# A change to a kernel

A Trainium2 kernel in Tile for eight cores. Each change is traced through the code before it is run; then its result is given, and at the end why.

## The inputs

From the reference program:

~~~python
kernel_name = 'mk_adaln_d1_jaxref_r8_88c12a'
_drawn_inputs = setup_float32
def setup_float32(seed: int=0):
    np.random.seed(seed)
    _w = jnp.asarray
    def _L0_attn_setup():
        import math
        import jax, jax.numpy as jnp
        import numpy as np
        B, T, D = (2, 256, 256)
        NH, NKV = (32, 8)
        HD = D // NH
        key = jax.random.key(0)
        kx, kq, kk, kv, ko = jax.random.split(key, 5)
        s = 1.0 / math.sqrt(D)
        return {'x': jax.random.normal(kx, (B, T, D), dtype=jnp.float32), 'wq': jax.random.normal(kq, (D, NH * HD), dtype=jnp.float32) * s, 'wk': jax.random.normal(kk, (D, NKV * HD), dtype=jnp.float32) * s, 'wv': jax.random.normal(kv, (D, NKV * HD), dtype=jnp.float32) * s, 'wo': jax.random.normal(ko, (NH * HD, D), dtype=jnp.float32) * s}
    _L0_attn_in = _L0_attn_setup()
    def _L0_ffn_setup():
        import jax, jax.numpy as jnp
        import numpy as np
        TOP_K = 4
        key = jax.random.key(0)
        ks = jax.random.split(key, 8)
        B, S, D, E, H, HS = (2, 256, 256, 16, 128, 512)
        scaled = lambda k, shape, fan: jax.random.normal(k, shape, jnp.float32) * fan ** (-0.5)
        return {'x': jax.random.normal(ks[0], (B, S, D), jnp.float32), 'w_router': scaled(ks[1], (D, E), D), 'we1': scaled(ks[2], (E, D, H), D), 'we3': scaled(ks[3], (E, D, H), D), 'we2': scaled(ks[4], (E, H, D), H), 'ws1': scaled(ks[5], (D, HS), D), 'ws3': scaled(ks[6], (D, HS), D), 'ws2': scaled(ks[7], (HS, D), HS)}
    _L0_ffn_in = _L0_ffn_setup()
    _L0_c = _w((lambda *s: np.random.randn(*s).astype(np.float32) * 0.05)(2, 256))
    _L0_wmod = _w((lambda *s: np.random.randn(*s).astype(np.float32) * 0.05)(256, 6 * 256) * 256 ** (-0.5))
    _d = {'L0_attn_x': _L0_attn_in['x'], 'L0_attn_wq': _L0_attn_in['wq'], 'L0_attn_wk': _L0_attn_in['wk'], 'L0_attn_wv': _L0_attn_in['wv'], 'L0_attn_wo': _L0_attn_in['wo'], 'L0_ffn_w_router': _L0_ffn_in['w_router'], 'L0_ffn_we1': _L0_ffn_in['we1'], 'L0_ffn_we3': _L0_ffn_in['we3'], 'L0_ffn_we2': _L0_ffn_in['we2'], 'L0_ffn_ws1': _L0_ffn_in['ws1'], 'L0_ffn_ws3': _L0_ffn_in['ws3'], 'L0_ffn_ws2': _L0_ffn_in['ws2'], 'L0_c': _L0_c, 'L0_wmod': _L0_wmod}
    _x0 = _d['L0_attn_x']
    _d['L0_attn_x'] = jax.random.normal(jax.random.fold_in(jax.random.key(0), 1), (2, 1024, 256), dtype=_x0.dtype)
    del _x0
    return _d
def setup_float32(seed=0):
    import zlib
    import numpy as np
    out = dict(_drawn_inputs(seed))
    spreads = {}
    factors = {}
    for name, (base, spread) in spreads.items():
        noise = np.random.default_rng([zlib.crc32(name.encode()), seed]).standard_normal(out[name].shape)
        drawn = base * np.exp(spread * noise) if base else spread * noise
        out[name] = jnp.asarray(drawn.astype(out[name].dtype))
    for name, factor in factors.items():
        out[name] = (out[name] * factor).astype(out[name].dtype)
    return out
def setup_inputs():
    return {k: jnp.asarray(v).astype(jnp.bfloat16) for k, v in setup_float32(0).items()}
~~~

## The kernel

This version passes the check below.

~~~python
import concourse.bass as bass
from concourse import mybir
from concourse.libnrt import (
    PhysicalAddress,
    get_dma_mask_from_physical,
    logical_to_physical_core_id,
)
BF = mybir.dt.bfloat16
F32 = mybir.dt.float32
ACT = mybir.ActivationFunctionType
ALU = mybir.AluOpType
AX = mybir.AxisListType
ENG = mybir.EngineType
ALL8 = ("core_a", "core_b", "hbm")
QUAD = ("core_b", "hbm")
EPS = 1e-5
def input_shard_spec():
    return {
        "L0_attn_x": ("core_a", None, None),
        "L0_c": ("core_a", None),
        "L0_attn_wq": (None, QUAD),
        "L0_attn_wk": (None, QUAD),
        "L0_attn_wv": (None, QUAD),
    }
def core_plan(arm):
    me = arm.logical
    base = me - me % 8
    phys = [
        logical_to_physical_core_id(base + r, arm.node_id_4, trn_type="TRN2")
        for r in range(8)
    ]
    masks = [get_dma_mask_from_physical(phys[me % 8], p) for p in phys]
    return me % 8, phys, masks
def pick(mask, n, taken=0):
    free = [e for e in range(16) if (mask & ~taken) >> e & 1]
    assert len(free) >= n
    return sum(1 << e for e in free[:n])
CHUNKS = [[(0, 1), (2, 3)], [(4, 5)], [(6, 7)]]
def kernel(tc, ins, outs):
    nc = tc.nc
    x_d = ins["L0_attn_x"]
    out_d = outs[0]
    V, S, G, T, SY = nc.vector, nc.scalar, nc.gpsimd, nc.tensor, nc.sync
    n_of = [sum(32 * len(g) for g in c) for c in CHUNKS]
    where = {}
    for ci, c in enumerate(CHUNKS):
        off = 0
        for g in c:
            for qi in g:
                where[qi] = (ci, g, off)
            off += 32 * len(g)
    pid = SY.partition_id()
    rq = pid % 4
    with (
        tc.sbuf_pool(name="const", bufs=1) as cp,
        tc.sbuf_pool(name="work", bufs=2) as wp,
        tc.psum_pool(name="ps_s", bufs=2) as ps_s,
        tc.psum_pool(name="ps_o", bufs=1) as ps_o,
        tc.psum_pool(name="ps_m", bufs=3) as ps_m,
    ):
        yall = [cp.tile([n, 4, 64], BF, name=f"yall{i}") for i, n in enumerate(n_of)]
        gath = [cp.tile([n, 8, 256], BF, name=f"gath{i}") for i, n in enumerate(n_of)]
        def mt(shape, dt, name):
            return ps_m.tile(shape, dt, name=name, tag="m")
        xsb = cp.tile([128, 8, 256], BF, name="xsb")
        xt = x_d[0].rearrange("(t p) d -> p t d", p=128)
        ccol = cp.tile([128, 2], BF, name="ccol")
        wqr = cp.tile([128, 2, 64], BF, name="wqr")
        wkr = cp.tile([128, 2, 16], BF, name="wkr")
        wv = cp.tile([128, 2, 16], BF, name="wv")
        wmod = cp.tile([128, 2, 1536], BF, name="wmod")
        wmv = ins["L0_wmod"].rearrange("(p k) c -> p k c", k=2)
        warm = cp.tile([1, 2], F32, name="warm")
        SY.dma_start(out=xsb[:, 0:1, :], in_=xt[:, 0:1, :])
        S.dma_start(out=ccol[:], in_=ins["L0_c"].rearrange("o (p k) -> (o p) k", k=2))
        S.dma_start(out=wqr[:], in_=ins["L0_attn_wq"].rearrange("(p k) c -> p k c", k=2))
        SY.dma_start(out=wmod[:, :, 0:512], in_=wmv[:, :, 0:512])
        SY.dma_start(out=wkr[:], in_=ins["L0_attn_wk"].rearrange("(p k) c -> p k c", k=2))
        SY.dma_start(out=xsb[:, 1:2, :], in_=xt[:, 1:2, :])
        SY.dma_start(out=wv[:], in_=ins["L0_attn_wv"].rearrange("(p k) c -> p k c", k=2))
        SY.dma_start(out=xsb[:, 2:4, :], in_=xt[:, 2:4, :])
        SY.dma_start(out=xsb[:, 4:8, :], in_=xt[:, 4:8, :])
        wo = cp.tile([128, 2, 256], BF, name="wo")
        wr = cp.tile([128, 2, 2, 16], BF, name="wr")
        w1 = cp.tile([128, 16, 2, 128], BF, name="w1")
        w3 = cp.tile([128, 16, 2, 128], BF, name="w3")
        w2 = cp.tile([128, 16, 256], BF, name="w2")
        s1 = cp.tile([128, 2, 512], BF, name="s1")
        s3 = cp.tile([128, 2, 512], BF, name="s3")
        s2 = cp.tile([128, 4, 256], BF, name="s2")
        SY.dma_start(out=wmod[:, :, 512:1536], in_=wmv[:, :, 512:1536])
        SY.dma_start(out=wo[:], in_=ins["L0_attn_wo"].rearrange("(p k) c -> p k c", k=2))
        for h in range(2):
            SY.dma_start(out=wr[:, :, h, :], in_=ins["L0_ffn_w_router"].rearrange("(p k) c -> p k c", k=2))
        SY.dma_start(out=s1[:], in_=ins["L0_ffn_ws1"].rearrange("(p k) c -> p k c", k=2))
        SY.dma_start(out=s3[:], in_=ins["L0_ffn_ws3"].rearrange("(p k) c -> p k c", k=2))
        xres = []
        for ci, c in enumerate(CHUNKS):
            t = cp.tile([n_of[ci], 256], BF, name=f"xres{ci}")
            off = 0
            for g in c:
                L = 32 * len(g)
                xv = x_d[0, 128 * g[0] : 128 * g[0] + 4 * L, :].rearrange("(r i) d -> r i d", r=4)
                SY.dma_start(out=t[off : off + L, :], in_=xv[bass.ds(rq, 1), :, :].rearrange("o i d -> (o i) d"))
                off += L
            xres.append(t)
        SY.dma_start(out=w1[:], in_=ins["L0_ffn_we1"].rearrange("e (p k) h -> p e k h", k=2))
        SY.dma_start(out=w3[:], in_=ins["L0_ffn_we3"].rearrange("e (p k) h -> p e k h", k=2))
        SY.dma_start(out=s2[:], in_=ins["L0_ffn_ws2"].rearrange("(e p) d -> p e d", p=128))
        SY.dma_start(out=w2[:], in_=ins["L0_ffn_we2"].rearrange("e p d -> p e d"))
        identf = cp.tile([128, 128], F32, name="identf")
        ident = cp.tile([128, 128], BF, name="ident")
        idle = cp.tile([128, 512], BF, name="idle")
        V.memset(idle[:], 0.0)
        mhalf = cp.tile([128, 2], F32, name="mhalf")
        V.memset(mhalf[:], -0.5)
        wqp = cp.tile([128, 2, 2, 128], BF, name="wqp")
        wkp = cp.tile([128, 2, 128], BF, name="wkp")
        V.memset(wqp[:], 0.0)
        V.memset(wkp[:], 0.0)
        vaug = cp.tile([128, 8, 2, 32], BF, name="vaug")
        V.memset(vaug[:], 0.0)
        V.memset(vaug[:, :, :, 8:9], 1.0)
        G.memset(identf[:], 1.0)
        G.affine_select(out=identf[:], in_=identf[:], pattern=[[-1, 128]], compare_op=ALU.is_equal, fill=0.0, base=0, channel_multiplier=1)
        V.tensor_copy(ident[:], identf[:])
        fold = cp.tile([128, 2, 9], BF, name="fold")
        iw = ident[:].rearrange("p (t g z) -> p t g z", g=2, z=32)
        for t in range(2):
            for sg, z0 in ((1.0, 0), (-1.0, 16)):
                for kk in range(2):
                    qd = wqp[:, kk].rearrange("p j (g t z) -> p t j g z", g=2, t=2)[:, t, :, :, z0 : z0 + 8]
                    qs = wqr[:, kk, :].rearrange("p (g t j d) -> p t j g d", g=2, t=2, j=2)[:, t]
                    V.tensor_scalar_mul(qd, qs, sg)
                kd = wkp[:].rearrange("p k (g t z) -> p t k g z", g=2, t=2)[:, t, :, :, z0 : z0 + 8]
                V.tensor_scalar_mul(kd, wkr[:].rearrange("p k (g d) -> p k g d", g=2), sg)
        msk = cp.tile([128, 2], F32, name="msk")
        iz = identf[:].rearrange("p (g t z) -> p t g z", g=2, t=2)
        for t in range(2):
            V.reduce_sum(msk[:, t : t + 1], iz[:, t], axis=AX.XY)
        th_c = cp.tile([128, 2], F32, name="th_c")
        sc = cp.tile([128, 2], F32, name="sc")
        sch = cp.tile([128, 2], F32, name="sch")
        sc_hi = cp.tile([128, 2], BF, name="sc_hi")
        sc_lo = cp.tile([128, 2], BF, name="sc_lo")
        S.activation(th_c[:], ccol[:], ACT.Tanh, scale=0.5)
        V.scalar_tensor_tensor(sc[:], th_c[:], 1.0, ccol[:], op0=ALU.add, op1=ALU.mult)
        V.tensor_scalar_mul(sch[:], sc[:], 0.5)
        V.tensor_copy(sc_hi[:], sch[:])
        def vecs(secs, name):
            mvp = mt([128, 4], F32, "mvp")
            for m, sec in enumerate(secs):
                wsec = wmod[:, :, 256 * sec : 256 * sec + 256].rearrange("p k (c l) -> p k l c", l=2)
                for l in range(2):
                    for k in range(2):
                        T.matmul(mvp[:, 2 * m + l : 2 * m + l + 1], lhsT=wsec[:, k, l, :], rhs=sc_hi[:, k : k + 1], start=(k == 0), stop=(k == 1))
            mv = cp.tile([128, 4], F32, name=name)
            V.tensor_copy(mv[:, 0:2], mvp[:, 0:2])
            V.tensor_scalar_add(mv[:, 2:4], mvp[:, 2:4], 1.0)
            return mv
        schb = cp.tile([128, 2, 2, 128], BF, name="schb")
        def gate(sec, name):
            gp = mt([128, 256], F32, "gp")
            n = 0
            for part in range(2):
                for k in range(2):
                    T.matmul(gp[:], lhsT=schb[:, part, k, :], rhs=wmod[:, k, 256 * sec : 256 * sec + 256], start=(n == 0), stop=(n == 3))
                    n += 1
            mag = wp.tile([128, 256], F32, name="mag")
            sg = wp.tile([128, 256], F32, name="sg")
            o = cp.tile([128, 256], F32, name=name)
            S.activation(mag[:], gp[:], ACT.Abs, scale=2.0)
            V.tensor_scalar(sg[:], gp[:], 0.0, 0.5, op0=ALU.is_ge, op1=ALU.subtract)
            V.scalar_tensor_tensor(o[:], mag[:], 0.5, sg[:], op0=ALU.max, op1=ALU.mult)
            return o
        qt = cp.tile([128, 2, 1024], BF, name="qt")
        kt = cp.tile([128, 2, 1024], BF, name="kt")
        blocks = [(0,), (1,), (2, 3), (4, 5), (6, 7)]
        stq = cp.tile([128, 5], F32, name="stq")
        stk = cp.tile([128, 5], F32, name="stk")
        def pre(bi):
            tiles = blocks[bi]
            L = len(tiles)
            t0, n = tiles[0], 128 * L
            tok = slice(128 * t0, 128 * t0 + n)
            mvs = wp.tile([128, 2, 2], F32, name="mvs")
            for i, t in enumerate(tiles):
                st = wp.tile([128, 6], F32, name="st")
                V.bn_stats(st[:], xsb[:, t, :])
                V.bn_aggr(mvs[:, i, :], st[:])
            ve = wp.tile([128, 2], F32, name="ve")
            rstd = wp.tile([128, 2], F32, name="rstd")
            V.tensor_scalar_add(ve[:, :L], mvs[:, :L, 1], EPS)
            G.tensor_tensor(rstd[:, :L], ve[:, :L], mhalf[:, :L], op=ALU.pow)
            xn = wp.tile([128, 2, 256], BF, name="xn")
            for i, t in enumerate(tiles):
                V.tensor_scalar(xn[:, i, :], xsb[:, t, :], mvs[:, i, 0:1], rstd[:, i : i + 1], op0=ALU.subtract, op1=ALU.mult)
            yield
            hp = mt([128, 2, 256], BF, "hp")
            for i in range(L):
                xv = xn[:, i, :].rearrange("p (c k) -> p k c", k=2)
                for k in range(2):
                    T.transpose(hp[:, k, 128 * i : 128 * i + 128], xv[:, k, :], ident[:])
            ht = wp.tile([128, 2, 256], BF, name="ht")
            for k in range(2):
                if bi < 2 and k == 0:
                    S.activation(ht[:, k, :n], hp[:, k, :n], ACT.Identity, bias=mva[:, k : k + 1], scale=mva[:, 2 + k : 3 + k])
                else:
                    V.tensor_scalar(ht[:, k, :n], hp[:, k, :n], mva[:, 2 + k : 3 + k], mva[:, k : k + 1], op0=ALU.mult, op1=ALU.add)
            yield
            kp = mt([128, 256], F32, "kp")
            for k in range(2):
                T.matmul(kp[:, :n], lhsT=wkp[:, k, :], rhs=ht[:, k, :n], start=(k == 0), stop=(k == 1))
            S.activation(kt[:, 1, tok], kp[:, :n], ACT.Copy, scale=msk[:, 1:2])
            V.tensor_scalar(kt[:, 0, tok], kp[:, :n], msk[:, 0:1], -1.0e30, op0=ALU.mult, op1=ALU.max, accum_out=stk[:, bi : bi + 1])
            qp = mt([128, 2, 256], F32, "qp")
            for j in range(2):
                for k in range(2):
                    T.matmul(qp[:, j, :n], lhsT=wqp[:, k, j, :], rhs=ht[:, k, :n], start=(k == 0), stop=(k == 1))
            V.tensor_scalar(qt[:, :, tok], qp[:, :, :n], 0.0, -1.0e30, op0=ALU.add, op1=ALU.max, accum_out=stq[:, bi : bi + 1])
            vp = mt([128, 2, 2, 8], F32, "vp")
            for i in range(L):
                for k in range(2):
                    T.matmul(vp[:, i, :, :], lhsT=ht[:, k, 128 * i : 128 * i + 128], rhs=wv[:, k, :], start=(k == 0), stop=(k == 1))
            V.tensor_copy(vaug[:, t0 : t0 + L, :, 0:8], vp[:, :L])
            yield
        scale = 0.5 * 8.0 ** -0.5
        def spin(out):
            T.matmul(out, lhsT=idle[:, :128], rhs=idle[:], start=True, stop=True)
        def scores(qi, c, fill):
            sp = ps_s.tile([128, 2, 512], F32, name="sp")
            if fill:
                spin(sp[:, 0, :])
            for t in range(2):
                for g in range(2):
                    T.matmul(
                        sp[:, g, 256 * t : 256 * t + 256].rearrange("p (j q) -> p j q", j=2), lhsT=kt[64 * g : 64 * g + 64, t, 128 * c : 128 * c + 128],
                        rhs=qt[64 * g : 64 * g + 64, :, 128 * qi : 128 * qi + 128], start=True, stop=True)
            p = wp.tile([128, 2, 512], BF, name="p", bufs=6)
            S.activation(p[:], sp[:], ACT.Exp, scale=scale)
            if c == qi:
                pv = p[:].rearrange("p g (j q) -> p (g j) q", q=128)
                G.affine_select(out=pv, in_=pv, pattern=[[0, 8], [1, 128]], compare_op=ALU.is_ge, fill=0.0, base=0, channel_multiplier=-1)
            return p
        def values(op, qi, c, p):
            for g in range(2):
                o = 32 * (2 * (c % 2) + g)
                T.matmul(
                    op[o : o + 32, :], lhsT=vaug[:, c, g, :], rhs=p[:, g, :],
                    start=(c < 2), stop=(c + 2 > qi), skip_group_check=True)
        ybuf = {}
        def finish_q(op, qi):
            rows = 128 if qi else 64
            osb = wp.tile([128, 512], BF, name="osb")
            V.tensor_copy(osb[:rows, :], op[:rows, :])
            return osb, rows
        def make_y(osb, rows, qi):
            tp = mt([128, 4, 2, 9], F32, "tp")
            for j in range(4):
                T.matmul(tp[:, j, :, :], lhsT=osb[:rows, 128 * j : 128 * j + 128], rhs=fold[:rows, :, :], start=True, stop=True)
            ci, grp, off = where[qi]
            i = grp.index(qi)
            if i == 0:
                ybuf[grp] = wp.tile([128, 2, 64], BF, name="y")
            y = ybuf[grp]
            rec = wp.tile([128, 4, 2, 1], F32, name="rec")
            V.reciprocal(rec[:], tp[:, :, :, 8:9])
            yv = y[:, i, :].rearrange("p (g j d) -> p j g d", g=2, j=4)
            for g in range(2):
                V.tensor_tensor(yv[:, :, g, :], tp[:, :, g, 0:8], rec[:, :, g, :].broadcast_to([128, 4, 8]), op=ALU.mult)
            return i == len(grp) - 1
        def send_y(cc, sem, grp):
            ci, _, off = where[grp[0]]
            y = ybuf[grp]
            L = 32 * len(grp)
            for arm in tc.SwitchCoreId([ENG.Pool], n=256):
                rank, phys, masks = core_plan(arm)
                b4, s = rank - rank % 4, rank % 4
                taken, trs = 0, []
                for r in range(4):
                    m = pick(masks[b4 + r], 4, taken)
                    taken |= m
                    pa = PhysicalAddress.from_phys(phys[b4 + r])
                    lo = L * r % 128
                    trs.append(bass.RemoteDMATransfer(
                        dma_engine_mask=m,
                        srcs=[y[lo : lo + L, L * r // 128, :]],
                        dsts=[bass.Dst(yall[ci][off : off + L, s, :], rid=pa.rid, pnc=pa.pnc, write_sem=sem.sem)],
                    ))
                cc.remote_dma_fused(trs)
        folds = {}
        def ffn(cc, ci):
            n = n_of[ci]
            W = 128 // n
            yield
            yield
            cc.wait_inc(ysem[ci], 16 * len(CHUNKS[ci]), acquire=[yall[ci][:]])
            yield
            ytp = mt([128, 2, n], BF, "ytp")
            yv = yall[ci][:].rearrange("p s e -> p (s e)").rearrange("p (c k) -> p k c", k=2)
            for k in range(2):
                T.transpose(ytp[:, k, :], yv[:, k, :], ident[:n, :n])
            yt = wp.tile([128, 2, n], BF, name="yt")
            V.tensor_copy(yt[:], ytp[:])
            yield
            ap = mt([n, 256], F32, "ap")
            for k in range(2):
                T.matmul(ap[:], lhsT=yt[:, k, :], rhs=wo[:, k, :], start=(k == 0), stop=(k == 1))
            x1 = wp.tile([n, 256], F32, name="x1")
            V.tensor_tensor(x1[:], ap[:], ga[:n, :], op=ALU.mult)
            V.tensor_tensor(x1[:], x1[:], xres[ci][:], op=ALU.add)
            st = wp.tile([n, 6], F32, name="st2")
            mv2 = wp.tile([n, 2], F32, name="mv2")
            V.bn_stats(st[:], x1[:])
            V.bn_aggr(mv2[:], st[:])
            ve = wp.tile([n, 1], F32, name="ve2")
            rstd = wp.tile([n, 1], F32, name="rstd2")
            V.tensor_scalar_add(ve[:], mv2[:, 1:2], EPS)
            G.tensor_tensor(rstd[:], ve[:], mhalf[:n, 0:1], op=ALU.pow)
            yield
            yield
            xn = wp.tile([n, 256], BF, name="xn2")
            V.tensor_scalar(xn[:], x1[:], mv2[:, 0:1], rstd[:], op0=ALU.subtract, op1=ALU.mult)
            yield
            hp = mt([128, 2, n], BF, "hp2")
            xv = xn[:].rearrange("p (c k) -> p k c", k=2)
            for k in range(2):
                T.transpose(hp[:, k, :], xv[:, k, :], ident[:n, :n])
            ht = wp.tile([128, 2, n], BF, name="ht2")
            for k in range(2):
                V.tensor_scalar(ht[:, k, :], hp[:, k, :], mvb[:, 2 + k : 3 + k], mvb[:, k : k + 1], op0=ALU.mult, op1=ALU.add)
            yield "hold"
            lp = mt([128, 16], F32, "lp")
            wrv = wr[:].rearrange("p k h e -> p k (h e)")
            for w in range(W):
                for k in range(2):
                    T.matmul(lp[w * n : w * n + n, :], lhsT=ht[:, k, :], rhs=wrv[:, k, w * 16 // W : w * 16 // W + 16], start=(k == 0), stop=(k == 1), skip_group_check=True)
            cw = wp.tile([128, 16], F32, name="cw")
            def router():
                lg = wp.tile([128, 16], F32, name="lg")
                V.tensor_copy(lg[:], lp[:])
                m8 = wp.tile([128, 8], F32, name="m8")
                V.max(m8[:], lg[:])
                nm = wp.tile([128, 1], F32, name="nm")
                V.tensor_scalar_mul(nm[:], m8[:, 0:1], -1.0)
                ex = wp.tile([128, 16], F32, name="ex")
                S.activation(ex[:], lg[:], ACT.Exp, bias=nm[:])
                em = wp.tile([128, 16], F32, name="em")
                sm = wp.tile([128, 1], F32, name="sm")
                V.scalar_tensor_tensor(em[:], lg[:], m8[:, 3:4], ex[:], op0=ALU.is_ge, op1=ALU.mult, accum_out=sm[:])
                rs = wp.tile([128, 1], F32, name="rs")
                V.reciprocal(rs[:], sm[:])
                V.tensor_scalar(cw[:], em[:], rs[:], 0.4, op0=ALU.mult, op1=ALU.mult)
            ne, ns = 16 // W, 4 // W
            order = list(range(ne, ne + ns)) + list(range(ne))
            groups = [order[i : i + 2] for i in range(0, ne + ns, 2)]
            if W == 4:
                groups = [[ne], [0, 1], [2, 3]]
            gt = wp.tile([128, ne + ns, 128], BF, name="gt")
            last = ci == len(CHUNKS) - 1
            def products(slots):
                ab = mt([128, 2, 256], F32, "ab")
                for x, (we, ws) in enumerate(((w1, s1), (w3, s3))):
                    for k in range(2):
                        for w in range(W):
                            m = len(slots)
                            if slots[0] >= ne:
                                c0 = 128 * (ns * w + slots[0] - ne)
                                rhs = ws[:, k, c0 : c0 + 128 * m]
                                o = ab[w * n : w * n + n, x, : 128 * m]
                            else:
                                e0 = w * ne + slots[0]
                                rhs = we[:, e0 : e0 + m, k, :]
                                o = ab[w * n : w * n + n, x, : 128 * m].rearrange("p (e h) -> p e h", h=128)
                            T.matmul(o, lhsT=ht[:, k, :], rhs=rhs, start=(k == 0), stop=(k == 1), skip_group_check=True)
                return ab
            def gated(slots, ab, gg, at):
                wd = 128 * len(slots)
                th = wp.tile([128, 256], F32, name="th", bufs=3)
                S.activation(th[:, :wd], ab[:, 0, :wd], ACT.Tanh, scale=0.5)
                u = wp.tile([128, 256], F32, name="u", bufs=3)
                V.scalar_tensor_tensor(u[:, :wd], th[:, :wd], 1.0, ab[:, 0, :wd], op0=ALU.add, op1=ALU.mult)
                if slots[0] >= ne:
                    V.scalar_tensor_tensor(gg[:, at : at + wd], u[:, :wd], 0.1, ab[:, 1, :wd], op0=ALU.mult, op1=ALU.mult)
                else:
                    for i, sl in enumerate(slots):
                        c = slice(128 * i, 128 * i + 128)
                        V.scalar_tensor_tensor(gg[:, at + 128 * i : at + 128 * i + 128], u[:, c], cw[:, sl : sl + 1], ab[:, 1, c], op0=ALU.mult, op1=ALU.mult)
            def turn(slots, gg):
                gp = mt([128, 4, 128], BF, "gp2")
                for i in range(len(slots)):
                    T.transpose(gp[:, i, :], gg[:, 128 * i : 128 * i + 128], ident[:])
                i = 0
                while i < len(slots):
                    m = 1
                    while i + m < len(slots) and slots[i + m] == slots[i] + m:
                        m += 1
                    if last:
                        S.copy(gt[:, slots[i] : slots[i] + m, :], gp[:, i : i + m, :])
                    else:
                        V.tensor_copy(gt[:, slots[i] : slots[i] + m, :], gp[:, i : i + m, :])
                    i += m
            prev = None
            done, gg, turns = [], None, []
            for gi in range(len(groups) + 1):
                if gi < len(groups):
                    ab = products(groups[gi])
                    if gi == 0:
                        router()
                if prev:
                    if gg is None:
                        gg = wp.tile([128, 512], BF, name="gg", bufs=3)
                    gated(*prev, gg, 128 * len(done))
                    done += prev[0]
                if turns:
                    yield
                    turn(*turns.pop())
                if len(done) >= 3 or gi == len(groups):
                    turns.append((done, gg))
                    done, gg = [], None
                prev = (groups[gi], ab) if gi < len(groups) else None
                yield
            turn(*turns.pop())
            yield
            acc = mt([128, 256], F32, "moe")
            for i, sl in enumerate(order):
                for w in range(W):
                    rw = w2[:, w * ne + sl, :] if sl < ne else s2[:, w * ns + sl - ne, :]
                    T.matmul(acc[w * n : w * n + n, :], lhsT=gt[:, sl, w * n : w * n + n], rhs=rw, start=(i == 0), stop=(i == ne + ns - 1), skip_group_check=True)
                if i % 4 == 3 and i < ne + ns - 1:
                    yield
            xo = wp.tile([n, 256], BF, name="xo")
            if W == 1:
                t2 = wp.tile([128, 256], F32, name="t2f")
                V.tensor_tensor(t2[:], acc[:], gb[:], op=ALU.mult)
                V.tensor_tensor(xo[:], t2[:], x1[:], op=ALU.add)
            else:
                t2 = wp.tile([128, 256], BF, name="t2")
                V.tensor_tensor(t2[:], acc[:], gb[:], op=ALU.mult)
                if W not in folds:
                    f = cp.tile([128, n], BF, name=f"fold{W}")
                    V.tensor_tensor(f[:], ident[:, 0:n], ident[:, n : 2 * n], op=ALU.add)
                    for w in range(2, W):
                        V.tensor_tensor(f[:], f[:], ident[:, w * n : w * n + n], op=ALU.add)
                    folds[W] = f
                fp = mt([n, 256], F32, "fp")
                T.matmul(fp[:], lhsT=folds[W][:], rhs=t2[:], start=True, stop=True)
                V.tensor_tensor(xo[:], fp[:], x1[:], op=ALU.add)
            send_out(cc, osem[ci], ci, xo)
            store(cc, osem[ci], ci)
        def send_out(cc, sem, ci, xo):
            for arm in tc.SwitchCoreId([ENG.Pool], n=256):
                rank, phys, masks = core_plan(arm)
                pa = PhysicalAddress.from_phys(phys[0])
                cc.remote_dma_fused([bass.RemoteDMATransfer(
                    dma_engine_mask=pick(masks[0], 8),
                    srcs=[xo[:]],
                    dsts=[bass.Dst(gath[ci][:, rank, :], rid=pa.rid, pnc=pa.pnc, write_sem=sem.sem)],
                )])
        def store(cc, sem, ci):
            for arm in tc.SwitchCoreId([ENG.Pool, ENG.SP], n=256):
                rank, phys, masks = core_plan(arm)
                if rank == 0:
                    cc.wait_inc(sem, 64, acquire=[gath[ci][:]])
                    off = 0
                    for g in CHUNKS[ci]:
                        L = 32 * len(g)
                        for b in range(2):
                            ov = out_d[b, 128 * g[0] : 128 * g[0] + 4 * L, :].rearrange("(s i) d -> i s d", s=4)
                            SY.dma_start(out=ov, in_=gath[ci][off : off + L, 4 * b : 4 * b + 4, :])
                        off += L
        with tc.collective(
            replica_groups=[list(range(8))],
            shared_outs=[t[:] for t in yall + gath],
            sems=2 * len(CHUNKS),
        ) as cc:
            ysem, osem = cc.sems[: len(CHUNKS)], cc.sems[len(CHUNKS) :]
            with tc.manual_schedule(engines={ENG.PE, ENG.Activation}):
                pres = [pre(bi) for bi in range(len(blocks))]
                next(pres[0])
                for _ in range(3):
                    dm = mt([128, 512], F32, "dm")
                    for _ in range(4):
                        spin(dm[:])
                mva = vecs((0, 1), "mva")
                next(pres[0])
                next(pres[1])
                next(pres[0])
                V.tensor_tensor(fold[:], iw[:, 0, :, 0:9], iw[:, 1, :, 0:9], op=ALU.add)
                next(pres[1])
                def prep():
                    nonlocal ga, gb, mvb
                    next(pres[1])
                    next(pres[2])
                    yield
                    for bi in range(2, len(blocks)):
                        next(pres[bi])
                        if bi + 1 < len(blocks):
                            next(pres[bi + 1])
                        yield
                        next(pres[bi])
                        if bi == 2:
                            V.tensor_copy(schb[:, 0, :, :], sc_hi[:].unsqueeze(2).broadcast_to([128, 2, 128]))
                            V.tensor_tensor(sc_lo[:], sch[:], sc_hi[:], op=ALU.subtract)
                            V.tensor_copy(schb[:, 1, :, :], sc_lo[:].unsqueeze(2).broadcast_to([128, 2, 128]))
                        yield
                    ga = gate(2, "ga")
                    yield
                    mvb = vecs((3, 4), "mvb")
                    yield
                    gb = gate(5, "gb")
                    prep_busy[0] = False
                ga = gb = mvb = None
                bg = [prep()]
                units = [(qi, c) for qi in range(8) for c in range(qi + 1)]
                ops = {}
                pend, todo = [], []
                def flush():
                    qi = pend[0][0]
                    batch = [w for w in pend if w[0] == qi][:2]
                    if len(batch) < 2 and batch[0][1] != qi:
                        return
                    del pend[: len(batch)]
                    for _, c, p in batch:
                        if c == 0:
                            ops[qi] = ps_o.tile([128, 512], F32, name="op")
                        values(ops[qi], qi, c, p)
                    if c == qi:
                        todo.append((qi, finish_q(ops[qi], qi)))
                def after():
                    while todo:
                        qi, (osb, rows) = todo.pop(0)
                        if make_y(osb, rows, qi):
                            ci, grp, off = where[qi]
                            send_y(cc, ysem[ci], grp)
                            if grp == CHUNKS[ci][-1]:
                                bg.append(ffn(cc, ci))
                held, prep_busy = [], [True]
                def background():
                    for b in bg[:2]:
                        if b is not bg[0] and b in held:
                            continue
                        step = next(b, "end")
                        if step == "end":
                            bg.remove(b)
                        elif step == "hold":
                            held.append(b)
                for qi, c in units:
                    p = scores(qi, c, not (bg and (bg[0] in held or prep_busy[0])))
                    after()
                    if len(pend) >= 2:
                        flush()
                    pend.append((qi, c, p))
                    background()
                while pend:
                    flush()
                    after()
                while bg:
                    background()
~~~

## The check

Each version is built for the chip and then run in the instruction-level simulator with its race detector on. The run must end, and the outputs must be finite and agree with the reference within bounds. A version can fail by a data race, a semaphore race, a deadlock, NaN or inf, wrong values, a read of memory that it has not written, or a refusal by the build. The simulator fills memory that was never written with NaN and refuses most reads of bytes that still belong to an earlier tile. Tile gives a tile its slot at its first write; tiles of one tag take their slots in the order in which the code first writes them, while other ready work may be reordered; a deadlock over slots is found when the kernel is built.

## Change 1, to the kernel above

~~~diff
--- before.py
+++ after.py
@@ -54,6 +54,7 @@
     with (
         tc.sbuf_pool(name="const", bufs=1) as cp,
         tc.sbuf_pool(name="work", bufs=2) as wp,
+        tc.tile_pool(name="dram", bufs=1, space=bass.MemoryType.DRAM) as dp,
         tc.psum_pool(name="ps_s", bufs=2) as ps_s,
         tc.psum_pool(name="ps_o", bufs=1) as ps_o,
         tc.psum_pool(name="ps_m", bufs=3) as ps_m,
@@ -81,7 +82,7 @@
         SY.dma_start(out=xsb[:, 2:4, :], in_=xt[:, 2:4, :])
         SY.dma_start(out=xsb[:, 4:8, :], in_=xt[:, 4:8, :])
         wo = cp.tile([128, 2, 256], BF, name="wo")
-        wr = cp.tile([128, 2, 2, 16], BF, name="wr")
+        wr = cp.tile([128, 2, 16], BF, name="wr")
         w1 = cp.tile([128, 16, 2, 128], BF, name="w1")
         w3 = cp.tile([128, 16, 2, 128], BF, name="w3")
         w2 = cp.tile([128, 16, 256], BF, name="w2")
@@ -90,8 +91,7 @@
         s2 = cp.tile([128, 4, 256], BF, name="s2")
         SY.dma_start(out=wmod[:, :, 512:1536], in_=wmv[:, :, 512:1536])
         SY.dma_start(out=wo[:], in_=ins["L0_attn_wo"].rearrange("(p k) c -> p k c", k=2))
-        for h in range(2):
-            SY.dma_start(out=wr[:, :, h, :], in_=ins["L0_ffn_w_router"].rearrange("(p k) c -> p k c", k=2))
+        SY.dma_start(out=wr[:], in_=ins["L0_ffn_w_router"].rearrange("(p k) c -> p k c", k=2))
         SY.dma_start(out=s1[:], in_=ins["L0_ffn_ws1"].rearrange("(p k) c -> p k c", k=2))
         SY.dma_start(out=s3[:], in_=ins["L0_ffn_ws3"].rearrange("(p k) c -> p k c", k=2))
         xres = []
@@ -288,10 +288,8 @@
                         dsts=[bass.Dst(yall[ci][off : off + L, s, :], rid=pa.rid, pnc=pa.pnc, write_sem=sem.sem)],
                     ))
                 cc.remote_dma_fused(trs)
-        folds = {}
         def ffn(cc, ci):
             n = n_of[ci]
-            W = 128 // n
             yield
             yield
             cc.wait_inc(ysem[ci], 16 * len(CHUNKS[ci]), acquire=[yall[ci][:]])
@@ -330,121 +328,107 @@
             for k in range(2):
                 V.tensor_scalar(ht[:, k, :], hp[:, k, :], mvb[:, 2 + k : 3 + k], mvb[:, k : k + 1], op0=ALU.mult, op1=ALU.add)
             yield "hold"
-            lp = mt([128, 16], F32, "lp")
-            wrv = wr[:].rearrange("p k h e -> p k (h e)")
-            for w in range(W):
-                for k in range(2):
-                    T.matmul(lp[w * n : w * n + n, :], lhsT=ht[:, k, :], rhs=wrv[:, k, w * 16 // W : w * 16 // W + 16], start=(k == 0), stop=(k == 1), skip_group_check=True)
-            cw = wp.tile([128, 16], F32, name="cw")
+            lp = mt([n, 16], F32, "lp")
+            for k in range(2):
+                T.matmul(lp[:], lhsT=ht[:, k, :], rhs=wr[:, k, :], start=(k == 0), stop=(k == 1))
+            last = ci == len(CHUNKS) - 1
+            cbs = wp.tile([128, 16, n], BF, name="cbs")
+            m = 256 // n
+            groups = [list(range(e, e + m)) for e in list(range(16, 20, m)) + list(range(0, 16, m))]
+            gg = wp.tile([128, 20, n], BF, name="gg")
+            cw = wp.tile([n, 16], BF, name="cw")
             def router():
-                lg = wp.tile([128, 16], F32, name="lg")
+                lg = wp.tile([n, 16], F32, name="lg")
                 V.tensor_copy(lg[:], lp[:])
-                m8 = wp.tile([128, 8], F32, name="m8")
+                m8 = wp.tile([n, 8], F32, name="m8")
                 V.max(m8[:], lg[:])
-                nm = wp.tile([128, 1], F32, name="nm")
+                nm = wp.tile([n, 1], F32, name="nm")
                 V.tensor_scalar_mul(nm[:], m8[:, 0:1], -1.0)
-                ex = wp.tile([128, 16], F32, name="ex")
+                ex = wp.tile([n, 16], F32, name="ex")
                 S.activation(ex[:], lg[:], ACT.Exp, bias=nm[:])
-                em = wp.tile([128, 16], F32, name="em")
-                sm = wp.tile([128, 1], F32, name="sm")
+                em = wp.tile([n, 16], F32, name="em")
+                sm = wp.tile([n, 1], F32, name="sm")
                 V.scalar_tensor_tensor(em[:], lg[:], m8[:, 3:4], ex[:], op0=ALU.is_ge, op1=ALU.mult, accum_out=sm[:])
-                rs = wp.tile([128, 1], F32, name="rs")
+                rs = wp.tile([n, 1], F32, name="rs")
                 V.reciprocal(rs[:], sm[:])
                 V.tensor_scalar(cw[:], em[:], rs[:], 0.4, op0=ALU.mult, op1=ALU.mult)
-            ne, ns = 16 // W, 4 // W
-            order = list(range(ne, ne + ns)) + list(range(ne))
-            groups = [order[i : i + 2] for i in range(0, ne + ns, 2)]
-            if W == 4:
-                groups = [[ne], [0, 1], [2, 3]]
-            gt = wp.tile([128, ne + ns, 128], BF, name="gt")
-            last = ci == len(CHUNKS) - 1
-            def products(slots):
+            def spread():
+                if last:
+                    for h in range(2):
+                        cb = mt([128, 8, n], F32, "cb")
+                        for e in range(8):
+                            T.matmul(cb[:, e, :], lhsT=cw[:, 8 * h + e : 8 * h + e + 1].broadcast_to([n, 128]), rhs=ident[:n, :n], start=True, stop=True)
+                        S.copy(cbs[:, 8 * h : 8 * h + 8, :], cb[:])
+                else:
+                    cp_ = mt([16, n], BF, "cwp")
+                    T.transpose(cp_[:], cw[:], ident[:n, :n])
+                    cwt = wp.tile([16, n], BF, name="cwt")
+                    V.tensor_copy(cwt[:], cp_[:])
+                    cd = dp.tile([16, n], BF, name=f"cd{ci}")
+                    SY.dma_start(out=cd[:], in_=cwt[:])
+                    SY.dma_start(out=cbs[:], in_=cd[:].partition_broadcast(128))
+            def products(grp):
                 ab = mt([128, 2, 256], F32, "ab")
                 for x, (we, ws) in enumerate(((w1, s1), (w3, s3))):
-                    for k in range(2):
-                        for w in range(W):
-                            m = len(slots)
-                            if slots[0] >= ne:
-                                c0 = 128 * (ns * w + slots[0] - ne)
-                                rhs = ws[:, k, c0 : c0 + 128 * m]
-                                o = ab[w * n : w * n + n, x, : 128 * m]
-                            else:
-                                e0 = w * ne + slots[0]
-                                rhs = we[:, e0 : e0 + m, k, :]
-                                o = ab[w * n : w * n + n, x, : 128 * m].rearrange("p (e h) -> p e h", h=128)
-                            T.matmul(o, lhsT=ht[:, k, :], rhs=rhs, start=(k == 0), stop=(k == 1), skip_group_check=True)
+                    for i, e in enumerate(grp):
+                        for k in range(2):
+                            lw = we[:, e, k, :] if e < 16 else ws[:, k, 128 * (e - 16) : 128 * (e - 16) + 128]
+                            T.matmul(ab[:, x, i * n : i * n + n], lhsT=lw, rhs=ht[:, k, :], start=(k == 0), stop=(k == 1))
                 return ab
-            def gated(slots, ab, gg, at):
-                wd = 128 * len(slots)
+            def gated(grp, ab):
                 th = wp.tile([128, 256], F32, name="th", bufs=3)
-                S.activation(th[:, :wd], ab[:, 0, :wd], ACT.Tanh, scale=0.5)
+                S.activation(th[:], ab[:, 0, :], ACT.Tanh, scale=0.5)
                 u = wp.tile([128, 256], F32, name="u", bufs=3)
-                V.scalar_tensor_tensor(u[:, :wd], th[:, :wd], 1.0, ab[:, 0, :wd], op0=ALU.add, op1=ALU.mult)
-                if slots[0] >= ne:
-                    V.scalar_tensor_tensor(gg[:, at : at + wd], u[:, :wd], 0.1, ab[:, 1, :wd], op0=ALU.mult, op1=ALU.mult)
+                V.scalar_tensor_tensor(u[:], th[:], 1.0, ab[:, 0, :], op0=ALU.add, op1=ALU.mult)
+                go = gg[:, grp[0] : grp[0] + m, :].rearrange("p e n -> p (e n)")
+                if grp[0] >= 16:
+                    V.scalar_tensor_tensor(go, u[:], 0.1, ab[:, 1, :], op0=ALU.mult, op1=ALU.mult)
                 else:
-                    for i, sl in enumerate(slots):
-                        c = slice(128 * i, 128 * i + 128)
-                        V.scalar_tensor_tensor(gg[:, at + 128 * i : at + 128 * i + 128], u[:, c], cw[:, sl : sl + 1], ab[:, 1, c], op0=ALU.mult, op1=ALU.mult)
-            def turn(slots, gg):
-                gp = mt([128, 4, 128], BF, "gp2")
-                for i in range(len(slots)):
-                    T.transpose(gp[:, i, :], gg[:, 128 * i : 128 * i + 128], ident[:])
-                i = 0
-                while i < len(slots):
-                    m = 1
-                    while i + m < len(slots) and slots[i + m] == slots[i] + m:
-                        m += 1
-                    if last:
-                        S.copy(gt[:, slots[i] : slots[i] + m, :], gp[:, i : i + m, :])
-                    else:
-                        V.tensor_copy(gt[:, slots[i] : slots[i] + m, :], gp[:, i : i + m, :])
-                    i += m
+                    V.tensor_tensor(go, u[:], ab[:, 1, :], op=ALU.mult)
+            def weigh(e0, e1):
+                V.tensor_tensor(gg[:, e0:e1, :], gg[:, e0:e1, :], cbs[:, e0:e1, :], op=ALU.mult)
             prev = None
-            done, gg, turns = [], None, []
             for gi in range(len(groups) + 1):
                 if gi < len(groups):
                     ab = products(groups[gi])
                     if gi == 0:
                         router()
                 if prev:
-                    if gg is None:
-                        gg = wp.tile([128, 512], BF, name="gg", bufs=3)
-                    gated(*prev, gg, 128 * len(done))
-                    done += prev[0]
-                if turns:
-                    yield
-                    turn(*turns.pop())
-                if len(done) >= 3 or gi == len(groups):
-                    turns.append((done, gg))
-                    done, gg = [], None
+                    gated(*prev)
+                    if last and prev[0][0] < 16:
+                        weigh(prev[0][0], prev[0][0] + m)
+                    elif prev[0][-1] in (7, 15):
+                        weigh(prev[0][-1] - 7, prev[0][-1] + 1)
                 prev = (groups[gi], ab) if gi < len(groups) else None
                 yield
-            turn(*turns.pop())
-            yield
-            acc = mt([128, 256], F32, "moe")
-            for i, sl in enumerate(order):
-                for w in range(W):
-                    rw = w2[:, w * ne + sl, :] if sl < ne else s2[:, w * ns + sl - ne, :]
-                    T.matmul(acc[w * n : w * n + n, :], lhsT=gt[:, sl, w * n : w * n + n], rhs=rw, start=(i == 0), stop=(i == ne + ns - 1), skip_group_check=True)
-                if i % 4 == 3 and i < ne + ns - 1:
-                    yield
+                if gi == 0:
+                    spread()
             xo = wp.tile([n, 256], BF, name="xo")
-            if W == 1:
-                t2 = wp.tile([128, 256], F32, name="t2f")
+            order = list(range(16, 20)) + list(range(16))
+            if n == 128:
+                acc = mt([n, 256], F32, "moe")
+                for i, e in enumerate(order):
+                    rw = w2[:, e, :] if e < 16 else s2[:, e - 16, :]
+                    T.matmul(acc[:], lhsT=gg[:, e, :], rhs=rw, start=(i == 0), stop=(i == 19))
+                    if i % 4 == 3 and i < 19:
+                        yield
+                t2 = wp.tile([n, 256], F32, name="t2f")
                 V.tensor_tensor(t2[:], acc[:], gb[:], op=ALU.mult)
                 V.tensor_tensor(xo[:], t2[:], x1[:], op=ALU.add)
             else:
-                t2 = wp.tile([128, 256], BF, name="t2")
-                V.tensor_tensor(t2[:], acc[:], gb[:], op=ALU.mult)
-                if W not in folds:
-                    f = cp.tile([128, n], BF, name=f"fold{W}")
-                    V.tensor_tensor(f[:], ident[:, 0:n], ident[:, n : 2 * n], op=ALU.add)
-                    for w in range(2, W):
-                        V.tensor_tensor(f[:], f[:], ident[:, w * n : w * n + n], op=ALU.add)
-                    folds[W] = f
-                fp = mt([n, 256], F32, "fp")
-                T.matmul(fp[:], lhsT=folds[W][:], rhs=t2[:], start=True, stop=True)
+                acc = mt([128, 2, n], F32, "moet")
+                for h in range(2):
+                    for i, e in enumerate(order):
+                        rw = w2[:, e, 128 * h : 128 * h + 128] if e < 16 else s2[:, e - 16, 128 * h : 128 * h + 128]
+                        T.matmul(acc[:, h, :], lhsT=rw, rhs=gg[:, e, :], start=(i == 0), stop=(i == 19))
+                    if h == 0:
+                        yield
+                t2 = wp.tile([128, 2, n], BF, name="t2")
+                for h in range(2):
+                    S.activation(t2[:, h, :], acc[:, h, :], ACT.Copy, scale=gbc[:, h : h + 1])
+                fp = mt([n, 256], BF, "fp")
+                for h in range(2):
+                    T.transpose(fp[:, 128 * h : 128 * h + 128], t2[:, h, :], ident[:])
                 V.tensor_tensor(xo[:], fp[:], x1[:], op=ALU.add)
             send_out(cc, osem[ci], ci, xo)
             store(cc, osem[ci], ci)
@@ -489,7 +473,7 @@
                 V.tensor_tensor(fold[:], iw[:, 0, :, 0:9], iw[:, 1, :, 0:9], op=ALU.add)
                 next(pres[1])
                 def prep():
-                    nonlocal ga, gb, mvb
+                    nonlocal ga, gb, mvb, gbc
                     next(pres[1])
                     next(pres[2])
                     yield
@@ -509,8 +493,15 @@
                     mvb = vecs((3, 4), "mvb")
                     yield
                     gb = gate(5, "gb")
+                    one = cp.tile([1, 1], F32, name="one")
+                    V.memset(one[:], 1.0)
+                    gbp = mt([128, 2], F32, "gbp")
+                    for h in range(2):
+                        T.matmul(gbp[:, h : h + 1], lhsT=gb[0:1, 128 * h : 128 * h + 128], rhs=one[:], start=True, stop=True)
+                    gbc = cp.tile([128, 2], F32, name="gbc")
+                    V.tensor_copy(gbc[:], gbp[:])
                     prep_busy[0] = False
-                ga = gb = mvb = None
+                ga = gb = mvb = gbc = None
                 bg = [prep()]
                 units = [(qi, c) for qi in range(8) for c in range(qi + 1)]
                 ops = {}
~~~

### Trace

1. The diff, hunk by hunk.
 - New DRAM pool `dp`, bufs=1.
 - `wr` shrinks to [128,2,16] and is loaded by one DMA.
 - `folds` and `W` go.
 - `lp`, `cw` and the router's tiles shrink to n partitions; `cw` becomes BF.
 - `gg` becomes [128,20,n]; `cbs` [128,16,n] is new.
 - `spread`, `products`, `gated` and `weigh` put hidden units on partitions; `turn` and `gt` go.
 - The down projection has two forms: "moe" for n=128, and "moet" with `t2` and `fp` for n=64.
 - `prep` adds `one`, `gbp` and `gbc`; `gbc` joins the nonlocal names.

2. Sizes. `n_of` is 64+64=128, then 64 and 64. For n=128, m=2 and the groups are [16,17],[18,19],[0,1]..[14,15], ten of them. For n=64, m=4 gives [16..19],[0..3],[4..7],[8..11],[12..15]. Every group fills m*n=256 columns, so `th[:]`, `u[:]` and `ab[:, x, :]` are full, and no unwritten column reaches the Tanh.

3. Router. `lp[:]` is [n,16] from `ht[:, k, :]` (128 x n) and `wr[:, k, :]` (128 x 16). Both `wr` and `ht` use row 2p+k, so the contraction matches. The remaining chain uses n partitions throughout, and `cw` holds the 0.4 factor as before. The sum `sm` is still F32, so BF on `cw` rounds only a final product.

4. Does `products` keep its accumulation groups apart in one bank? `ab` is 2*256*4=2048 bytes, one bank. For each x and i, k=0 carries start and k=1 follows at once. The next start clears bits of the whole bank, but the earlier group is already complete, and the Trainium skill's PSUM page says a first_mm clears bits and not data. First trip, n=128: e=16, columns 0:128, weights `ws[:, k, 0:128]`. Middle, n=64: e=6 is i=2, columns 128:192. Last: e=15, i=3, columns 192:256. Each group ends before the next opens.

5. Is `go` laid out like `ab`? `gg[:, grp[0]:grp[0]+m, :]` flattened is (e n), and `ab` column is i*n+token. They agree. Each V instruction here has at most one PSUM input, `ab`; `u`, `th`, `gg` and `cbs` are in SBUF.

6. Is every expert weighed once, after its write and before its use? For n=128, `prev[0][-1] in (7,15)` fires on [6,7], giving weigh(0,8), and on [14,15], giving weigh(8,16). Chunk 1 fires on [4..7] and [12..15]. The last chunk weighs every group below 16, four at a time, which covers 0..16; groups from 16 on have 17, 19 as ends and are skipped, with 0.1 applied in `gated`. The final pass gi=len(groups) handles the last group, and the down projection follows. Each routed expert is multiplied exactly once.

7. `cbs` in the DMA branch. `cp_` [16,n] BF is the transpose of `cw` [n,16] with `ident[:n,:n]`. `cwt` goes to `cd`, and `cd[:].partition_broadcast(128)` has shape [128,16,n], the shape of `cbs`. The risk is the read of `cd` overtaking its write: the Trainium skill's DMA page says two DMAs on one queue are not ordered and need a completion semaphore. Here `cd` is a tile of `dp`, whose accesses are tracked and given semaphores, so the second DMA waits for the first. The names `cd0` and `cd1` differ, and chunk 1 does not rewrite chunk 0's bytes. No dtype cast occurs, so the SP queue is legal. The order holds through that tracking.

8. `cbs` in the last chunk. `cw[:, e:e+1].broadcast_to([64,128])` is lhsT and `ident[:64,:64]` rhs, giving out[p,j]=cw[j,e] on all 128 partitions. `cb` is 8*64*4=2048 bytes, one bank. Eight single matmuls use disjoint columns. Two copies write experts 0..7 and 8..15. All of `cbs` is written before gi=2, when weigh(0,4) first reads it.

9. Can the three slots of tag "m" deadlock, with PE and Activation in program order? In the last chunk: lp, ab0, cb, cb, ab1. lp is freed by `V.tensor_copy(lg[:], lp[:])`. ab0 stays until `gated` at gi=1, written after the spread. With ab0 and two cb live the count is three; each cb is freed by an `S.copy` that needs only its own matmuls. ab1 then takes a freed slot. Even if it had to take ab0's slot, the Tanh on ab0 needs no later PE work. In the other chunks one `cwp` and perhaps a `tp` are freed by V. No cycle forms.

10. SBUF slots: `gg` and `cbs` have two slots and three users. Chunk 2 passes "hold" only as `bg[0]`, after chunk 1 is finished, and chunk 0's readers lie earlier on PE and V. Growth is 2*5120 and 2*4096 bytes against removed `gt` and `gg` tiles; total usage stays far under 208 KiB.

11. `gbc`. `gb[0:1, 128h:128h+128]` F32 against `one` [1,1] F32 gives gbp[p,h]=gb[0,128h+p]. Row 0 suffices because `schb` broadcasts one vector, so all rows of `gp` are equal. `one` is memset first. Could a chunk read `gbc` while it is None? It is read after "hold", which requires prep to have left `bg[0]`; no yield was added in prep, and nonlocal finds the binding `ga = gb = mvb = gbc = None`.

12. Down projection. For n=128, lhsT `gg[:, e, :]` is hidden x token and `w2[:, e, :]` hidden x 256, so acc is token x feature, scaled by `gb[:]` with 128 rows. For n=64, acc[p,h,token] is feature 128h+p; h=0's twenty matmuls end before h=1's start. Scale `gbc[:, h:h+1]` matches that feature. `T.transpose(fp[:, 128h:..], t2[:, h, :], ident[:])` maps 128 x 64 to 64 x 128 in BF, the input's dtype, at unit step and even length. `fp` and `x1` then add as 64 x 256. Values agree with the old form.

13. Does an SP wait block the new DMAs for ever? Rank 0's `store` waits on `osem[0]` for all cores' `send_out(0)`. Chunk 1's spread comes after it, and no other core needs that spread to send chunk 0. Chunk 0's own spread precedes its `store`. Wait counts on `ysem` and `osem` are untouched, so nothing circular appears.

14. Weighing. No fault stands. The riskiest access is the DRAM round trip through `cd`, closed by `cd = dp.tile([16, n], BF, name=f"cd{ci}")`, which puts it under tracking. Residual doubt lies in builder checks on the step-0 stationary operand and the F32 one-row matmul, for which the Trainium skill gives no prohibition. The forecast is a pass.

Verdict before the run: it passes the check (chance of passing: 83 in 100).

### Result

The version passed the check.

## Why change 1 passed

A near version read memory that it had not written, or went out of bounds:

~~~text
concourse.bass_interp.WorkerFailure: Worker process crashed during simulation: 1 (exit code 1), 2 (exit code 1), 3 (exit code 1), 4 (exit code 1), 5 (exit code 1), 7 (exit code 1), 8 (exit code 1)
Worker 1 raised RuntimeError: Attempt to read data for sbuf tensor gg_3172 (id: 228) accessed memory that's potentially conflicting with
- gg_1263 (line 338, id: 133)
(The other workers' errors are in this exception's `raised`, and on stderr.)
~~~

From that version to this one:

~~~diff
--- before.py
+++ after.py
@@ -396,5 +396,7 @@
                 if prev:
                     gated(*prev)
-                    if prev[0][-1] in (7, 15) and not last:
+                    if last and prev[0][0] < 16:
+                        weigh(prev[0][0], prev[0][0] + m)
+                    elif prev[0][-1] in (7, 15):
                         weigh(prev[0][-1] - 7, prev[0][-1] + 1)
                 prev = (groups[gi], ab) if gi < len(groups) else None
@@ -402,8 +404,4 @@
                 if gi == 0:
                     spread()
-                if last and gi in (2, 4):
-                    weigh(8 * (gi // 2) - 8, 8 * (gi // 2))
-            if last:
-                pass
             xo = wp.tile([n, 256], BF, name="xo")
             order = list(range(16, 20)) + list(range(16))
~~~

The place where it could most easily break is the order of `gated` and `weigh` in the last chunk. There n is 64, m is 4, and the groups are [16..19], [0..3], [4..7], [8..11], [12..15]. At pass gi, `gated(*prev)` writes group gi-1 into `gg`, so pass 2 writes experts 0..3 and pass 3 writes 4..7.

The near version called `weigh(8 * (gi // 2) - 8, 8 * (gi // 2))` at gi 2, which is `weigh(0, 8)`. That multiplies `gg[:, 0:8, :]` while 4..7 wait for pass 3. `gg` has two slots in `wp` (bufs=2) and three users, so the third tile most likely sits where the first one was. The message fits: the read of `gg_3172` conflicts with `gg_1263`. The message names the tiles, not the expert columns. At gi 4, `weigh(8, 16)` had the same fault with 12..15.

The passing version calls `weigh(prev[0][0], prev[0][0] + m)` directly after `gated(*prev)`, so only the four experts just written are read. In the other chunks the `elif` fires on 7 and 15, when all eight experts are written.

The rule is the check's, confirmed by the message: most reads of bytes that still belong to an earlier tile are refused.

The trace in hindsight. Step 6 decided it. It asked whether each expert is weighed after its write and ran the right groups, though its close counts the multiplications rather than stating that `gated` comes first. Step 10 had the two slots and three users that the near version's message turns on, but did not join them to step 6. Step 14 ranked the `cd` round trip as the riskiest access; the near version broke at `weigh` instead. Step 7 rested on Tile tracking a `dp` tile, and step 14 left open the step-0 stationary operand and the F32 one-row matmul. The pass settles these for the build and the simulator; on a chip they are not run.

To carry over. When a per-group multiply is batched or moved within a pipelined loop, list for each pass which groups are already written and compare them with the range the multiply reads, above all where a pool's slots are fewer than its users.
